# A change to a kernel

A Trainium2 kernel in raw Bass. Each change is traced through the code before it is run; then its result is given, and at the end why.

## The inputs

From the reference program:

~~~python
kernel_name = 'mk_gps_d1_gnn_r32_a1e355'
~~~

The reference program's inputs, by name, type and shape:

~~~text
x: float32 [3125, 256]
src: int32 [50000]
dst: int32 [50000]
edge_weight: float32 [50000]
L0_gnn_W: float32 [512, 256]
L0_gnn_b: float32 [256]
L0_mix_w_qkv: float32 [768, 256, 5]
L0_mix_bn_gamma: float32 [768]
L0_mix_bn_beta: float32 [768]
L0_mix_w_dw: float32 [768, 1, 5]
L0_mix_w_pw: float32 [768, 32, 1]
L0_mix_w_res: float32 [256, 512, 1]
L0_mix_b_res: float32 [256]
L0_ffn_Wr: float32 [256, 8]
L0_ffn_br: float32 [8]
L0_ffn_ln_g: float32 [8, 256]
L0_ffn_ln_b: float32 [8, 256]
L0_ffn_W1: float32 [8, 256, 1024]
L0_ffn_b1: float32 [8, 1024]
L0_ffn_W2: float32 [8, 1024, 256]
L0_ffn_b2: float32 [8, 256]
~~~

## The kernel

This version passes the check below. Parts that the changes do not touch are left out, as marked.

~~~python
from contextlib import ExitStack
import numpy as np
import concourse.bass as bass
from concourse import mybir
ALU = mybir.AluOpType
ACT = mybir.ActivationFunctionType
AX = mybir.AxisListType.X
F32 = mybir.dt.float32
BF16 = mybir.dt.bfloat16
F16 = mybir.dt.float16
I32 = mybir.dt.int32
I16 = mybir.dt.int16
ds = bass.ds
N, C, E = 3125, 256, 50000
T = 125
NT = N // T
EC = E // T
KC = 20
NK = EC // KC
GE = 32
NQ = GE
NF = 4
CODE = 0x1000
ROW = 0xFFF
TOP = 0x3000
LOW = 0x3FFF
EG = 8
BG = 128 // GE
KG = (KC * T + 2 * NT * (GE - 1)) // GE
assert NK * KC == EC and KG <= 128
GM = (EC * T + NT * (GE - 1)) // GE
EB = -(-GM // BG)
SB = -(-GM // EG)
EU = SB + NT - 1
EN = 2 * EU
UP = 228
RS = 8
RL = 3
BQ = 100
assert SB <= 2 * BQ and EU <= UP and UP % 12 == 0
SPARE = 2 * BQ * EG
MID = float(KG * GE // 2)
Q3 = 768
OC = Q3 // 128
NG = 16
TC = 500
NE, H = 8, 1024
TB = (2 * N + NE * 127) // 128
ZG = NE + 2
ZW = C + ZG
LA = [0, 3, 6, 9, 12, 13]
LN_ = 3
WIDE = 6
ROUND = 12582912.0
CEIL = 127.0 / 128 - 0.5 + 1.0 / 256
FLOOR = -0.5 + 1.0 / 256
SR = 8
YB = 5
AHEAD = 10
EARLY = 3
G0 = OC * 7
G1 = G0 + 9
GT = 16
GH = 6
SEG = NT + 3
def up(n):
    return (n - 1.0) / n - 0.5 + 0.5 / n
def down(n):
    return -0.5 + 0.5 / n
LN_EPS = 1e-5
MAXNORM = float(np.float32(1.0 - 1e-5))
REACH = float(np.arctanh(np.float64(MAXNORM)))
MIN_NORM = 1e-15
ATT_EPS = 1e-15
GR = 2 * RS
def need(eng, sem, count):
    if isinstance(count, int) and count <= 0:
        return
    eng.wait_ge(sem, count)
def over(eng, count, ring, body, ahead=0, peel=1):
    last = (count - ahead) // ring
    for t in range(min(peel * ring, count)):
        body(t, t % ring, t // ring)
    if last > peel:
        with eng.Fori(peel, last) as i:
            for s in range(ring):
                body(i * ring + s, s, i)
    for t in range(max(peel, last) * ring, count):
        body(t, t % ring, t // ring)
def tiles_to(k):
    return AHEAD + min((NT - AHEAD) * k // (NK - 1), NT - AHEAD)
def third(t):
    return (t + 1) // 3
def mark(seg):
    return G1 + (EU - GT - G1) * seg // SEG
def build(nc, io):
    with ExitStack() as ctx:
        def sb(name, shape, dt=F32):
            return ctx.enter_context(nc.sbuf_tensor(name, shape, dt))
        def sem(name):
            return ctx.enter_context(nc.semaphore(name))
        A = sb("arena_a", [128, OC * N])
        CC = sb("arena_c", [128, NT * C + 2 * N + GR * C])
        D = sb("arena_d", [128, 4 * H])
        ED = sb("arena_e", [128, 4 * H])
        X = sb("x", [128, NT, C])
# ... lines 107 to 110 left out
        small = sb("small", [128, 1500])
        bn = sb("bn", [128, 50 * OC])
        def cutter(area):
            at = [0]
            def cut(n, dt=F32):
                a = area[:, at[0]:at[0] + n]
                at[0] += n
                return a if dt == F32 else a.bitcast(dt)
            return cut
        HC = A[:, :].rearrange("p (j n) -> p j n", j=OC)
        W1 = A[:, 0:NE * 2 * H].rearrange("p (e k h) -> p e k h", e=NE, k=2)
        b2s = A[:, NE * 2 * H:NE * 2 * H + NE * C].rearrange("p (e c) -> p e c", e=NE)
        ACC = CC[0:T, 2 * N:2 * N + NT * C].rearrange("p (t c) -> p t c", t=NT)
        S = CC[:, 0:2 * N]
        HT = S.rearrange("p (k n) -> p k n", k=2)
        R = CC[:, NT * C + 2 * N:]
        ring = R.rearrange("p (g c) -> p g c", g=GR)
        W2 = CC[:, 0:NE * 8 * C].rearrange("p (e k c) -> p e k c", e=NE, k=8)
        cut = cutter(small)
        iota, ident, ones = [cut(128) for _ in range(3)]
        pcol = cut(1)
# ... lines 132 to 146 left out
        prod = A[0:T, 0:NT * EC // 2].bitcast(F16).rearrange("p (t c k) -> p t c k", t=NT, c=KC)
        cut = cutter(A[:, NT * EC // 2:])
        same = cut((KC - 1) * EC // 2, BF16)[0:T, :].rearrange("p (s n) -> p s n", s=KC - 1)
        tile_c = cut(EC // 2, BF16)[0:T, :]
        pc = cut(EC)[0:T, :]
        e_q = cut(EC // 2, BF16)[0:T, :]
        member = A[0:T, NT * EC:NT * EC + NT * EC // 2].bitcast(BF16).rearrange("p (t c k) -> p t c k", t=NT, c=KC)
        cut = cutter(A)
        hotq = [cut(NQ * KC // 2, BF16)[0:T, :].rearrange("p (a q c) -> p a q c", q=NQ, c=2) for _ in range(2)]
        hotf = [cut(NF * NQ * KC // 2, BF16)[0:T, :].rearrange("p (a n c) -> p a n c", n=NF * NQ, c=2) for _ in range(2)]
        cut = cutter(A[:, 15000:])
        src_i, dst_i = [cut(EC, I32)[0:T, :] for _ in range(2)]
        w_e, src_f, tile_f, e1 = [cut(EC)[0:T, :] for _ in range(4)]
        w_bits = w_e.bitcast(I32)
        zero = S[:, 3750:3750 + SPARE // BQ * GE * NF // 2]
        cut = cutter(A[:, 15000:])
        hotp = [cut(64 * KC, BF16)[0:T, :].rearrange("p (a n c) -> p a n c", n=128, c=4) for _ in range(2)]
        hb = [cut(C)[0:T, :] for _ in range(2)]
        ybuf = [cut(C)[0:T, :] for _ in range(2)] + [R[0:T, 2700 + C * s:2700 + C * s + C] for s in range(YB - 2)]
        cut = cutter(ED)
        field = cut(NF * EC // 2, BF16)[0:T, :].rearrange("p (f c) -> p f c", f=NF)
        iota_c = cut(128 * 4 // 2, BF16)[0:T, :].rearrange("p (n c) -> p n c", c=4)
        staged = cut(NK * GE * NF // 2)
        ebase = staged[0:T, 0:NT * NK // 2].bitcast(F16)
        stage = staged.bitcast(BF16).rearrange("p (k n) -> p k n", k=NK)
        didx = cut(NK, I32)
        keep_on = cut((NK - 1) * NT // 2 + 1, BF16)[:, 0:(NK - 1) * NT].rearrange("p (k t) -> p k t", t=NT)
        carry = [cut(GE * NF // 2, BF16)[0:NT, :] for _ in range(2)]
        gfirst_t = cut(NK)[0:NT, :]
        cut = cutter(ED[:, 3700:])
        trow, srow, nrow = [cut(n, I32) for n in (UP // 4, UP // 3, UP // 3)]
        cut = cutter(A[:, 11500:])
        iota_u, ubase, usb = [cut(UP) for _ in range(3)]
        ustep, ufrac, uneed = [cut(UP // 2, BF16)[0:NT, :] for _ in range(3)]
        usel = cut(UP, BF16).rearrange("p (q u) -> p q u", q=2)
        udiag = cut(3 * NT)[0:NT, :].rearrange("p (k t) -> p k t", k=3)
        ucol = cut(3)[0:NT, :]
        utile, uneed_f, upack = [cut(UP)[0:1, :] for _ in range(3)]
        place_hot = A[0:NT, 10000:10000 + NK * 64].bitcast(BF16).rearrange("p (k n) -> p k n", k=NK)
        cut = cutter(ED)
        recs_raw = cut(4 * 128 * NF // 2, BF16)[0:BQ, :].rearrange("p (q e f) -> p q e f", q=2, f=NF)
        wcols = cut(2 * UP)
        gix = cut(4 * BQ, I32)
        rowb = cut(UP, BF16)
        cut = cutter(ED)
        code = [cut(2 * UP, I32) for _ in range(2)]
        code += [a[:, 0:2 * UP].bitcast(I32) for a in (ED[:, 2108:2656], ED[:, 2656:3656])]
        cut = cutter(ED)
        hot = [cut(T * 4, BF16).rearrange("p (n c) -> p n c", c=8) for _ in range(2)]
        cut = cutter(ED[:, 2656:])
        sel = [cut(T) for _ in range(SR)]
        cut = cutter(R)
        cut(2 * EC)
        gcmp = cut(NK * NT).rearrange("p (k t) -> p k t", k=NK)
        in_tile, in_chunk = [cut(NT * NK) for _ in range(2)]
        assert 2 * EC + 3 * NK * NT <= 2700
        cut = cutter(R[:, GR * C - 256:])
        ident_b, tri_b, ones_b = [cut(64, BF16) for _ in range(3)]
        ident_h = cut(64, F16)
        cut = cutter(R)
        pa, pb = [cut(EC)[0:T, :] for _ in range(2)]
        cut = cutter(R)
        bits = [cut(EC, I32)[0:T, :] for _ in range(3)] + [w_bits]
        codes = [field[:, f, :].bitcast(I16) for f in range(NF)]
        e_p = bn[0:T, 40:40 + EC // 2].bitcast(BF16)
        cut = cutter(D)
        ng, gcum, gcum2, gfirst, koff, delta = [cut(NT * NK) for _ in range(6)]
        tot_b = cut(NT * NK // 2, BF16)[0:T, :]
        dest, over_, spare, keep = [cut(NK) for _ in range(4)]
        dumped = cut(NK)
        nblk, bcum = [cut(NT) for _ in range(2)]
        u3 = cut(3 * NT).rearrange("p (k t) -> p k t", k=3)
        ucum = cut(NT)
        cut = cutter(D)
        wq = cut(2 * Q3).rearrange("p (k c) -> p k c", k=2)
        bd = cut(OC * 128).rearrange("p (j c) -> p j c", j=OC)
        wres = cut(4 * C).rearrange("p (k c) -> p k c", k=4)
        bres = cut(C)[0:T, :]
        iota_g = D[:, 4096 - T * 4:4096].bitcast(BF16).rearrange("p (n c) -> p n c", c=8)
        cut = cutter(D)
        oT = [cut(500).rearrange("p (k n) -> p k n", k=4) for _ in range(2)]
        osq = cut(512)[0:T, :]
        cut = cutter(bn)
        dw, gamma, beta, bna, bnb, bnt = [cut(OC) for _ in range(6)]
        bst = cut(42 * OC).rearrange("p (j i k) -> p j i k", j=OC, i=7)
        bmv = cut(2 * OC).rearrange("p (j k) -> p j k", j=OC)
        cut = cutter(S)
        ab = [cut(2 * Q3)[0:T, :] for _ in range(2)]
        den = [cut(512)[0:T, :] for _ in range(2)]
        rden, vr = [cut(512)[0:T, :] for _ in range(2)]
        o = [cut(512)[0:T, :] for _ in range(2)]
        ksum = cut(NG)[0:T, :]
        cut = cutter(D)
        zT = [cut(2 * T).rearrange("p (k n) -> p k n", k=2) for _ in range(2)]
        cut = cutter(D)
        lists = [cut(LN_ * 256, BF16)[0:T, :].rearrange("p (a n c) -> p a n c", a=LN_, c=4) for _ in range(2)]
        owner = [cut(LN_ * 6 * TB, BF16)[0:T, :].rearrange("p (a f b c) -> p a f b c", a=LN_, f=3, c=4) for _ in range(2)]
# ... lines 244 to 246 left out
        emin = cut(NE)[0:T, :]
        cut = cutter(D)
        gel = [cut(H) for _ in range(2)]
        W1b = [a.rearrange("p (k h) -> p k h", k=2) for a in (D[:, 2 * H:4 * H], ED[:, 0:2 * H])]
        xsb = [ED[:, 2880 + ZW * s:2880 + ZW * s + ZW] for s in range(4)]
        cut = cutter(node)
        xeT = [cut(2 * 128).rearrange("p (k n) -> p k n", k=2) for _ in range(2)]
        ysb = [cut(C) for _ in range(2)]
        cut = cutter(ED)
        lg, oh1, oh2, cand, t1, t2 = [cut(200)[0:T, :].rearrange("p (t e) -> p t e", t=NT) for _ in range(6)]
        cs, pos, logit0 = [cut(200)[0:T, :] for _ in range(3)]
        m1, m2, i1, i2, e21, den1 = [cut(NT)[0:T, :] for _ in range(6)]
        sl = cut(2 * NT)[0:T, :].rearrange("p (t c) -> p t c", t=NT)
        bexp, bend, adj8 = [cut(NE)[0:T, :] for _ in range(3)]
        bcmp = cut(TB * NE)[0:1, :].rearrange("p (b e) -> p b e", b=TB)
        brow = cut(TB)[0:1, :]
        slot_b = sl.rearrange("p t c -> p (t c)")
        slot_f = cut(2 * NT)[0:T, :]
        wrap = cut(200)[0:T, :]
        msum_b = cut(100, BF16)[0:T, :]
        assert NE * 2 * H + NE * C <= OC * N
        cut = cutter(bn)
        fetch, home = [cut(TB, I32) for _ in range(2)]
        lcol, ocol = [cut(TB) for _ in range(2)]
        gates = sb("gates", [128, ZG * NT])[0:T, :].rearrange("p (t e) -> p t e", t=NT)
        rz, zbias = gates[:, :, NE], gates[:, :, NE + 1]
        wcol = cut(4)
        pone, ppad = [cut(1) for _ in range(2)]
        expert_row = CC[:, NE * 8 * C:NE * 8 * C + TB].bitcast(I32)
        ps = ctx.enter_context(nc.psum_tensor("ps", [128, 8, 512], F32))
        psf = ps[:, :, :].rearrange("p b n -> p (b n)")
        def unit_sums(u):
            return ps[0:T, 6 + u % 2, 0:C]
        ld_src, ld_edges, ld_w, ld_bd = sem("ld_src"), sem("ld_edges"), sem("ld_w"), sem("ld_bd")
        ld_x = [sem(f"ld_x{u}") for u in range(5)]
        ld_g = sem("ld_g")
        zeroed, bd_zeroed = sem("zeroed"), sem("bd_zeroed")
        filled = sem("filled")
        pool_c = sem("pool_c")
        dve_step, pool_step = sem("dve_step"), sem("pool_step")
        row_in = sem("row_in")
        row_out = sem("row_out")
        act_go = sem("act_go")
        mix_added, m_gb = sem("mixing_added"), sem("m_gb")
        mixed = sem("mixed")
        ft_ready, f2_ready = sem("ft_ready"), sem("f2_ready")
        e_tile, e_mem, e_pairs, e_field = sem("edge_tiles"), sem("edge_members"), sem("edge_pairs"), sem("edge_fields")
        e_part, e_read, e_place = sem("edge_partial_groups"), sem("edge_places_read"), sem("edge_first_places")
        e_left, e_carry = sem("edge_groups_left"), sem("edge_groups_carried")
        e_offs = sem("edge_offsets")
        e_bits = sem("edge_weight_bits")
        e_cnt, e_totb, e_pre = sem("edge_counts"), sem("edge_counts_copied"), sem("edge_prefixes")
        e_groups, e_small = sem("edge_groups"), sem("edge_tile_totals")
        e_prod, e_slot = sem("edge_products"), sem("edge_slots_summed")
        e_dest, e_hot, e_mm, e_stage = sem("edge_dest"), sem("edge_hot"), sem("edge_sort_mm"), sem("edge_staged")
        e_scat, e_tr, e_rec = sem("edge_scattered"), sem("edge_transposed"), sem("edge_records")
        u_steps, u_mm, u_rows = sem("unit_steps"), sem("unit_mm"), sem("unit_rows")
        landed, freed = sem("superblocks_landed"), sem("superblocks_free")
        ln_ready, hb_ready = sem("ln_ready"), sem("hb_ready")
        tp_done, tp_evac = sem("tp_done"), sem("tp_evac")
        y_mm, y_ready, acc_ready, acc_init = sem("y_mm"), sem("y_ready"), sem("acc_ready"), sem("acc_init")
        y_out = [sem(f"y_stored{k}") for k in range(YB)]
        qk_mm, qk_act, qk_dve = sem("qk_mm"), sem("qk_act"), sem("qk_dve")
        bn_ready, hc_ready, bd_ready = sem("bn_ready"), sem("hc_ready"), sem("bd_ready")
        p_h, p_s, a_h, a_s, a_root = sem("mix_h"), sem("mix_s"), sem("mix_h_out"), sem("mix_s_out"), sem("mix_root")
        v_eps, a_den, v_at = sem("mix_eps"), sem("mix_den"), sem("mix_attention")
        p_tr, a_oT, a_sq, p_ft, a_out = sem("mix_tr"), sem("mix_oT"), sem("mix_sq"), sem("mix_ft"), sem("mix_out")
        recs_in = sem("recs_in")
        gix_ready = sem("gix_ready")
        gth = [sem(f"gathered{k}") for k in range(GR)]
        hot_ready, selm, g_mm, g_acc = sem("selection_hot"), sem("selection_ready"), sem("g_mm"), sem("g_acc")
        n_x, n_v, n_p = sem("node_rows"), sem("node_stats"), sem("node_rows_of_pool")
        z_tr, z_T, z_lg = sem("z_tr"), sem("z_T"), sem("z_lg")
# ... lines 320 to 334 left out
        def _(sp):
# ... lines 336 to 352 left out
            for t in range(NT):
                sp.wait_ge(y_ready, t + 1)
                sp.dma_start(y_t[:, t, :], ybuf[t % YB]).then_inc(y_out[t % YB], 16)
                if t == AHEAD + 4:
# ... lines 357 to 361 left out
                    sp.dma_start(beta, io["bn_beta"]).then_inc(ld_w, 16)
                    sp.dma_start(wres, io["w_resT"].rearrange("(k p) c -> p k c", p=128)).then_inc(ld_w, 16)
                    sp.dma_start(bres, io["b_res"].partition_broadcast(T)).then_inc(ld_w, 16)
            sp.wait_ge(e_scat, 16 * NK)
# ... lines 366 to 368 left out
            for a in range(4):
                sp.dma_start(bd[32 * a:32 * a + 32, :, 32 * a:32 * a + 32],
                             io["w_pwT"].rearrange("k (j a c) -> k j a c", j=OC, a=4)[:, :, a, :]).then_inc(ld_bd, 16)
            def load_w2(e):
                sp.dma_start(W2[:, e, :, :], io["W2"][e]).then_inc(w2_in, 16)
            sp.wait_ge(u_rows, 1)
            left = {}
            for s in range(SB):
                d = s - (RS - RL)
                if d >= 0:
# ... lines 379 to 383 left out
                    sp.sem_inc(freed, 1)
                for b in range(2 * s, min(2 * s + 2, EB)):
                    sp.wait_ge(gth[b % GR], 16 * (b // GR + 1))
                sp.sem_inc(landed, 1)
# ... lines 388 to 414 left out
        def _(pool):
            P = nc.gpsimd
            count = [0]
            def chain(ins):
                count[0] += 1
                ins.then_inc(pool_step, 1)
                pool.wait_ge(pool_step, count[0])
# ... lines 422 to 471 left out
            for k in range(YB):
                pool.wait_ge(y_out[k], 16 * len(range(k, NT, YB)))
            pool.wait_ge(gix_ready, 1)
            for b in range(EB):
# ... lines 476 to 480 left out
                pool.indirect_dma_start(ring[:, b % GR, :], None, io["y_d"],
                                        bass.IndirectOffsetOnAxis(gix[:, at:at + 1], 0)).then_inc(gth[b % GR], 16)
            pool.wait_ge(g_acc, EU)
            pool.wait_ge(mixed, 1)
            for t in range(2, NT, 3):
# ... lines 486 to 495 left out
            def fetch_tokens(b):
                need(pool, m_xt, b - 3)
                need(pool, m_wc, b - 3)
                pool.indirect_dma_start(xsb[b % 4], None, io["z_d"],
                                        bass.IndirectOffsetOnAxis(fetch[:, b:b + 1], 0)).then_inc(xs_in[b % 4], 16)
# ... lines 501 to 513 left out
        def _(pe):
# ... lines 515 to 519 left out
            for d in range(1, KC):
                lo = NK * d if d > 1 else 0
                nc.tensor.matmul(ps[0:T, 3, lo:EC], ident_b[0:T, 0:T], same[:, d - 1, lo:EC], start=(d == 1), stop=False)
            pe.wait_ge(e_totb, 1)
# ... lines 524 to 526 left out
            def turn(t):
                pe.wait_ge(hb_ready, t + 1)
                need(pe, tp_evac, t - 1)
                for k in range(2):
                    mm = nc.tensor.transpose(ps[:, 4 - 2 * (t % 2), 128 * k:128 * k + T],
                                             hb[t % 2][:, 128 * k:128 * k + 128], ident[0:T, 0:T])
                mm.then_inc(tp_done, 1)
            def nodes(t):
                pe.wait_ge(tp_evac, t + 1)
                need(pe, y_ready, t - 2)
                need(pe, acc_ready, t - 2)
                for k in range(2):
                    mm = nc.tensor.matmul(ps[0:T, 5 + t % 3, :], HT[:, k, T * t:T * t + T], gnn2[:, k, :], start=(k == 0), stop=(k == 1))
                mm.then_inc(y_mm, 1)
            def tile(t):
                if t + 1 < NT:
                    turn(t + 1)
                nodes(t)
# ... lines 545 to 583 left out
            psb = psf[:, 0:256].bitcast(BF16)
            for q in range(2):
                for j in range(2):
                    at = 128 * (2 * q + j)
                    mm = nc.tensor.transpose(psb[:, at:at + BQ], recs_raw[:, q, 128 * j:128 * j + 128, 0], ident_b[0:BQ, 0:BQ])
            mm.then_inc(e_tr, 1)
            pe.wait_ge(u_rows, 1)
            pe.wait_ge(y_ready, NT)
            pe.wait_ge(acc_ready, NT)
            for f in range(NF):
                for j in range(2):
                    for q in range(2):
                        mm = nc.tensor.matmul(ps[:, (1, 2, 5, 6)[f], UP * j:UP * j + UP], recs_raw[:, q, 128 * j:128 * j + 128, f],
                                              usel[0:BQ, q, :], start=(q == 0), stop=(q == 1))
            mm.then_inc(e_tr, 1)
            pe.wait_ge(e_rec, 3)
            blocks = {}
            def sum_edges(u):
                if u % 3 == 0:
                    packed = pe.value_load(srow[0:1, u // 3:u // 3 + 1], min_val=0, max_val=2 ** 24 - 1)
                    for i in range(3):
                        blocks[u + i] = pe.compute_val((packed >> 8 * i) & 255)
                s = blocks.pop(u)
                at = nc.s_assert_within(pe.compute_val((s & (RS - 1)) * 2), 0, GR - 2,
                                        skip_runtime_bounds_check_because="three bits, doubled")
                pe.wait_ge(landed, pe.compute_val(s + 1))
                pe.wait_ge(selm, 2 * u + 2)
                need(pe, g_acc, u - 1)
                for j in range(2):
                    mm = nc.tensor.matmul(unit_sums(u), sel[(2 * u + j) % SR], ring[:, ds(at + j, 1), :].rearrange("p a c -> p (a c)"),
                                          start=(j == 0), stop=(j == 1))
                mm.then_inc(g_mm, 1)
            pe.wait_ge(ld_w, 16 * 11)
            def project(n):
                i, j = n // OC, n % OC
                w = min(TC, N - i * TC)
                need(pe, qk_act, n - OC + 1)
                for k in range(2):
                    mm = nc.tensor.matmul(ps[:, j, 0:w], wq[:, k, 128 * j:128 * j + 128], HT[:, k, i * TC:i * TC + w],
                                          start=(k == 0), stop=(k == 1))
                mm.then_inc(qk_mm, 1)
            for n in range(7 * OC):
                project(n)
                sum_edges(n)
            for u in range(G0, G1):
                sum_edges(u)
            def channel_rows(t):
                pe.wait_ge(hc_ready, OC)
                pe.wait_ge(qk_act, OC * 7)
                need(pe, a_h, t)
                for j in range(OC):
                    mm = nc.tensor.transpose(psf[0:T, 128 * j:128 * j + 128], HC[:, j, T * t:T * t + T], ident)
                mm.then_inc(p_h, 1)
            def channel_sums(t):
                pe.wait_ge(bd_ready, 1)
                need(pe, a_s, t)
                for j in range(OC):
                    mm = nc.tensor.matmul(psf[0:T, 1024 + 128 * j:1152 + 128 * j], HC[:, j, T * t:T * t + T], bd[:, j, :],
                                          start=True, stop=True)
                mm.then_inc(p_s, 1)
            def mix_transpose(t):
                pe.wait_ge(v_at, 5 * (t + 1))
                need(pe, a_oT, t)
                for k in range(4):
                    mm = nc.tensor.transpose(ps[:, 4, 128 * k:128 * k + T], o[t % 2][:, 128 * k:128 * k + 128], ident[0:T, 0:T])
                mm.then_inc(p_tr, 1)
            def mix_out(t):
                pe.wait_ge(a_oT, t + 1)
                need(pe, a_out, t)
                for k in range(4):
                    mm = nc.tensor.matmul(ps[0:T, 5, 0:C], oT[t % 2][:, k, :], wres[:, k, :],
                                          start=(k == 0), stop=(k == 3))
                mm.then_inc(p_ft, 1)
            for s in range(SEG):
                lo, hi = mark(s), mark(s + 1)
                cut4 = [lo + (hi - lo) * q // 4 for q in range(5)]
                if s < NT:
                    channel_rows(s)
                for b in range(cut4[0], cut4[1]):
                    sum_edges(b)
                if s < NT:
                    channel_sums(s)
                for b in range(cut4[1], cut4[2]):
                    sum_edges(b)
                if 2 <= s < NT + 2:
                    mix_transpose(s - 2)
                for b in range(cut4[2], cut4[3]):
                    sum_edges(b)
                if s >= 3:
                    mix_out(s - 3)
                for b in range(cut4[3], cut4[4]):
                    sum_edges(b)
            for u in range(EU - GT, EU):
                sum_edges(u)
            pe.wait_ge(g_acc, EU)
            def logits(t):
                pe.wait_ge(z_T, t + 1)
                for k in range(2):
                    mm = nc.tensor.matmul(ps[0:T, 7, NE * t:NE * (t + WIDE)], zT[t % 2][:, k, :],
                                          Wr[:, k, :].unsqueeze(1).to_broadcast([128, WIDE, NE]), start=(k == 0), stop=(k == 1))
                mm.then_inc(z_lg, 1)
            def token_transposes(t):
                if t % 3 == 2:
                    pe.wait_ge(n_p, third(t))
                else:
                    pe.wait_ge(n_x, t + 1 - third(t))
                need(pe, z_T, t - 1)
                for k in range(2):
                    mm = nc.tensor.transpose(ps[:, t % 2, 128 * k:128 * k + T], X[0:T, t, 128 * k:128 * k + 128], ident[0:T, 0:T])
                mm.then_inc(z_tr, 1)
# ... lines 694 to 702 left out
            nc.tensor.matmul(ps[0:T, 0, 0:200], late, msum_b, start=True, stop=True).then_inc(prefixed, 1)
            for g in range(len(LA) - 1):
                pe.wait_ge(l_hot, g + 1)
                pe.wait_ge(l_own, g + 1)
                pe.wait_ge(l_tile, g + 1)
                for i in range(4 * LA[g], min(4 * LA[g + 1], 2 * NT)):
                    a = i // 4 - LA[g]
                    mm = nc.tensor.matmul(ps[:, 2, 0:2 * TB], lists[g % 2][:, a, :, i % 4],
# ... lines 711 to 715 left out
            def ex_x(b, s, r):
                need(pe, m_xn, b + 1)
                need(pe, m_xe, 2 * b)
                for k in range(2):
                    mm = nc.tensor.transpose(ps[:, 6, 128 * k:128 * k + 128], xsb[s][:, 128 * k:128 * k + 128], ident)
                mm.then_inc(m_xt, 1)
            def ex_1(b, s):
                need(pe, m_xe, 2 * (b + 1))
                need(pe, m_w1, b + 1)
                need(pe, m_ge, b - 1)
                for j in range(8):
                    for k in range(2):
                        mm = nc.tensor.matmul(psf[:, 1024 * s + 128 * j:1024 * s + 128 * j + 128],
                                              W1b[s][:, k, 128 * j:128 * j + 128], xeT[s][:, k, :],
                                              start=(k == 0), stop=(k == 1))
                mm.then_inc(m_g1, 1)
            def ex_2(b, s, e):
                need(pe, m_ge, b + 1)
                need(pe, m_y, b - 1)
                out = ps[:, 4 + s, 0:C]
                for k in range(8):
                    mm = nc.tensor.matmul(out, gel[s][:, 128 * k:128 * k + 128], W2[:, ds(e, 1), k, :], start=(k == 0), stop=(k == 7))
                mm.then_inc(m_g2, 1)
            def expert_of(b):
                return pe.value_load(expert_row[0:1, ds(b, 1)], min_val=0, max_val=NE - 1)
            ex_x(0, 0, 0)
            def experts(b, s, r):
                ex_1(b, s % 2)
                if not isinstance(b, int) or b + 1 < TB:
                    ex_x(b + 1, (s + 1) % 4, r + (s + 1) // 4)
                if isinstance(b, int) and b == 1:
                    pe.wait_ge(w2_in, 16 * NE)
                if not isinstance(b, int) or b >= 1:
                    ex_2(b - 1, (s + 1) % 2, expert_of(b - 1))
# ... lines 750 to 752 left out
        def _(act):
# ... lines 754 to 763 left out
            def make_h(t):
                need(act, tp_done, t - 1)
                nc.scalar.activation(hb[t % 2], X[0:T, t, :], ACT.Identity, bias=hbias[:, t:t + 1],
                                     scale=scl[:, t:t + 1]).then_inc(hb_ready, 1)
            def turn_out(t):
                if t == 5:
                    act.wait_ge(filled, 16)
                act.wait_ge(tp_done, t + 1)
                nc.scalar.activation(HT[:, :, T * t:T * t + T],
                                     ps[:, 4 - 2 * (t % 2), 0:256].rearrange("p (k n) -> p k n", k=2)[:, :, 0:T],
                                     ACT.Copy).then_inc(tp_evac, 1)
            def nodes_out(t):
                act.wait_ge(y_mm, t + 1)
                need(act, y_out[t % YB], 16 * (t // YB))
                nc.scalar.activation(ybuf[t % YB], ps[0:T, 5 + t % 3, C:2 * C], ACT.Copy, scale=rs1[:, t:t + 1]).then_inc(y_ready, 1)
                nc.scalar.activation(ACC[:, t, :], ps[0:T, 5 + t % 3, 0:C], ACT.Copy, scale=rs1[:, t:t + 1]).then_inc(acc_ready, 1)
            def tile(t):
                if t + 2 < NT:
                    make_h(t + 2)
                if t + 1 < NT:
                    turn_out(t + 1)
                nodes_out(t)
            def stage_out(k):
                act.wait_ge(e_mm, k + 1)
                nc.scalar.activation(stage[:, k, :].rearrange("p (e f) -> p f e", f=NF),
                                     ps[:, k % 2, 0:NF * NQ].rearrange("p (f q) -> p f q", f=NF), ACT.Copy).then_inc(e_stage, 1)
            make_h(0)
            make_h(1)
            turn_out(0)
            for t in range(AHEAD):
                tile(t)
            def carry_out(k):
                act.wait_ge(e_left, k + 1)
                nc.scalar.activation(carry[k % 2].rearrange("p (f e) -> p f e", f=NF),
                                     ps[0:NT, 3, 0:NF * NQ].rearrange("p (e f) -> p f e", f=NF), ACT.Copy).then_inc(e_carry, 1)
            for k in range(NK):
                stage_out(k)
                for t in range(tiles_to(k), tiles_to(k + 1)):
                    tile(t)
                if k + 1 < NK:
                    carry_out(k)
            act.wait_ge(e_scat, 16 * NK)
            act.dma_start(recs_raw.rearrange("p q e f -> p q (e f)")[:, 1, :],
                          io["rec_d"][0:SPARE, :].rearrange("(q p g) n -> p q (g n)", q=2, p=BQ)[:, 1, :]).then_inc(recs_in, 16)
            act.wait_ge(gix_ready, 1)
            act.wait_ge(e_rec, 3)
            def select(b):
                if b >= EN:
                    return
                act.wait_ge(hot_ready, b // 8 + 1)
                need(act, g_mm, (b - SR) // 2 + 1)
                nc.scalar.activation(sel[b % SR], hot[b // 8 % 2][:, :, b % 8], ACT.Copy, scale=wcols[:, b:b + 1]).then_inc(selm, 1)
            def project_out(n):
                i, j = n // OC, n % OC
                w = min(TC, N - i * TC)
                act.wait_ge(qk_mm, n + 1)
                nc.scalar.activation(HC[:, j, i * TC:i * TC + w], ps[:, j, 0:w], ACT.Copy).then_inc(qk_act, 1)
            AH = 6
            for b in range(AH):
                select(b)
            for n in range(7 * OC):
                project_out(n)
                for b in range(2 * n, 2 * n + 2):
                    select(b + AH)
            act.wait_ge(row_in, 4)
            nc.scalar.activation(bnt, bnt, ACT.Sqrt).then_inc(row_out, 1)
            act.wait_ge(bn_ready, 1)
            for j in range(OC):
                nc.scalar.activation(HC[:, j, :], HC[:, j, :], ACT.Relu, bias=bnb[:, j:j + 1],
                                     scale=bna[:, j:j + 1]).then_inc(hc_ready, 1)
                for b in range(2 * G0 + 3 * j, 2 * G0 + 3 * j + 3):
                    select(b + AH)
            def rows_out(t):
                act.wait_ge(p_h, t + 1)
                need(act, v_at, 5 * (t - 1))
                h = psf[0:T, 0:Q3]
                nc.scalar.activation(ab[t % 2][:, 0:Q3], h, ACT.Copy)
                need(act, a_s, t)
                nc.scalar.activation(squares, h, ACT.Square, accum_out=sq_h[:, t:t + 1]).then_inc(a_h, 1)
            def sums_out(t):
                act.wait_ge(p_s, t + 1)
                s2 = psf[0:T, 1024:1024 + Q3]
                v_out = ab[t % 2][:, Q3:].rearrange("p (g c) -> p g c", g=8)
                v_in = s2.rearrange("p (g c) -> p g c", g=8)
                nc.scalar.activation(v_out[:, :, 0:64], v_in[:, :, 0:64], ACT.Relu)
                nc.scalar.activation(v_out[:, :, 64:96], v_in[:, :, 64:96], ACT.Copy)
                act.wait_ge(a_h, t + 1)
                nc.scalar.activation(squares, s2, ACT.Square, accum_out=sq_s[:, t:t + 1]).then_inc(a_s, 1)
                act.wait_ge(a_s, t + 1)
                nc.scalar.activation(root[:, t:t + 1], sq_h[:, t:t + 1], ACT.Sqrt, bias=sq_s[:, t:t + 1]).then_inc(a_root, 1)
            def denominators(t):
                act.wait_ge(v_eps, t + 1)
                nc.scalar.activation(den[t % 2].rearrange("p (g c) -> p g c", g=NG),
                                     ab[t % 2].rearrange("p (g c) -> p g c", g=NG)[:, :, 64:96], ACT.Identity,
                                     bias=epsc[:, t:t + 1]).then_inc(a_den, 1)
            def mix_copy(t):
                act.wait_ge(p_tr, t + 1)
                need(act, p_ft, t - 1)
                nc.scalar.activation(oT[t % 2], ps[:, 4, :].rearrange("p (k n) -> p k n", k=4)[:, :, 0:T], ACT.Copy).then_inc(a_oT, 1)
                need(act, a_sq, t)
                nc.scalar.activation(osq, o[t % 2], ACT.Square, accum_out=o2[:, t:t + 1]).then_inc(a_sq, 1)
            def mix_store(t):
                act.wait_ge(p_ft, t + 1)
                nc.scalar.activation(HC[0:T, 0:4, T * t:T * t + C // 4],
                                     ps[0:T, 5, 0:C].rearrange("p (q c) -> p q c", q=4), ACT.Copy).then_inc(a_out, 1)
            for s in range(SEG):
                lo, hi = mark(s), mark(s + 1)
                cut4 = [lo + (hi - lo) * q // 4 for q in range(5)]
                if 1 <= s < NT + 1:
                    denominators(s - 1)
                for b in range(2 * cut4[0], 2 * cut4[1]):
                    select(b + AH)
                if s < NT:
                    rows_out(s)
                for b in range(2 * cut4[1], 2 * cut4[2]):
                    select(b + AH)
                if s < NT:
                    sums_out(s)
                for b in range(2 * cut4[2], 2 * cut4[3]):
                    select(b + AH)
                if 2 <= s < NT + 2:
                    mix_copy(s - 2)
                for b in range(2 * cut4[3], 2 * cut4[4]):
                    select(b + AH)
                if s >= 3:
                    mix_store(s - 3)
            act.wait_ge(a_sq, NT)
            nc.scalar.activation(tmpa, o2, ACT.Sqrt).then_inc(row_out, 1)
            for t in range(NT):
                if t % 4 == 3:
                    for b in range(2 * (EU - GT + t // 4), 2 * (EU - GT + t // 4) + 2):
                        select(b + AH)
                act.wait_ge(ft_ready, t + 1)
                if t % 8 == 3:
# ... lines 898 to 904 left out
            nc.scalar.activation(tmpb, tmpa, ACT.Tanh).then_inc(row_out, 1)
            for b in range(2 * (EU - GT + GH) + AH, EN):
                select(b)
            for t in range(NT):
                act.wait_ge(z_tr, t + 1)
                need(act, z_lg, t - 1)
                nc.scalar.activation(zT[t % 2], ps[:, t % 2, 0:256].rearrange("p (k n) -> p k n", k=2)[:, :, 0:T], ACT.Copy).then_inc(z_T, 1)
                if t == NT - 2:
                    act.wait_ge(row_in, 6)
# ... lines 914 to 917 left out
            nc.scalar.activation(e21, e21, ACT.Exp).then_inc(row_out, 1)
            for g in range(len(LA) - 1):
                n = LA[g + 1] - LA[g]
                act.wait_ge(l_hot, g + 1)
                nc.scalar.activation(owner[g % 2][:, 0:n, 1, :, :], owner[g % 2][:, 0:n, 0, :, :], ACT.Copy, scale=pone[0:T, :]).then_inc(l_own, 1)
            def gelu(b, s, r):
                need(act, m_g1, b + 1)
                need(act, m_gb, 3 * (b + 1))
                need(act, m_g2, b - 1)
                for j in range(8):
                    ins = nc.scalar.activation(gel[s % 2][:, 128 * j:128 * j + 128],
                                               psf[:, 1024 * (s % 2) + 128 * j:1024 * (s % 2) + 128 * j + 128], ACT.Gelu,
                                               bias=b1c[s % 2][:, j:j + 1])
                ins.then_inc(m_ge, 1)
                if not isinstance(b, int) or b >= 1:
                    y_copy(b - 1, (s + 3) % 4)
            def y_copy(b, s):
                need(act, m_g2, b + 1)
                need(act, m_wc, b + 1)
                need(act, added, 16 * (b - 1))
                nc.scalar.activation(ysb[s % 2], ps[:, 4 + s % 2, 0:C], ACT.Copy, scale=wcol[:, s:s + 1]).then_inc(m_y, 1)
            over(act, TB, 4, gelu)
            y_copy(TB - 1, (TB - 1) % 4)
        @block.vector
        def _(v):
            V = nc.vector
            count = [0]
            def chain(ins):
                count[0] += 1
                ins.then_inc(dve_step, 1)
                v.wait_ge(dve_step, count[0])
# ... lines 949 to 980 left out
            def layer_aggr():
                chain(V.tensor_tensor(tmpa, stats[:, :, 2], stats[:, :, 5], ALU.add))
                V.tensor_tensor(mean_, stats[:, :, 1], stats[:, :, 4], ALU.add)
                chain(V.tensor_tensor(tmpb, stats[:, :, 1], stats[:, :, 4], ALU.subtract))
                chain(V.scalar_tensor_tensor(tmpb, tmpb, 0.25, tmpb, ALU.mult, ALU.mult))
                chain(V.tensor_scalar(mean_, mean_, 0.5, None, ALU.mult))
                chain(V.scalar_tensor_tensor(var_, tmpa, 1.0 / C, tmpb, ALU.mult, ALU.add))
# ... lines 988 to 1004 left out
            chain(V.tensor_scalar(nrm, tmpb, MIN_NORM, None, ALU.max))
            chain(V.tensor_scalar(tmpb, nrm, MAXNORM, None, ALU.min))
            V.tensor_scalar(cc_, tmpb, -1.0, 1.0, ALU.mult, ALU.add)
            chain(V.tensor_scalar(tmpa, tmpb, 1.0, None, ALU.add))
# ... lines 1009 to 1054 left out
            def slots(lo, hi):
                cols = slice(KC * lo, KC * hi)
                chain(V.tensor_scalar(pa.rearrange("p (k c) -> p k c", k=NK)[:, lo:hi, :],
                                      ps[0:T, 3, 0:EC].rearrange("p (c k) -> p k c", c=KC)[:, lo:hi, :], MID, None, ALU.add))
                chain(V.tensor_scalar(pb[:, cols], pa[:, cols], 1.0 / GE, down(GE), ALU.mult, ALU.add))
                chain(V.tensor_scalar(e_p[:, cols], pb[:, cols], ROUND, -ROUND, ALU.add, ALU.add))
                chain(V.scalar_tensor_tensor(e_q[:, cols], e_p[:, cols], -float(GE), pa[:, cols], ALU.mult, ALU.add))
# ... lines 1062 to 1075 left out
            def unit_rows():
                v.wait_ge(u_mm, 1)
                V.tensor_scalar(ubase, ps[:, 3, 0:UP], float(T), None, ALU.mult)
                V.tensor_scalar(utile, ps[0:1, 3, 0:UP], NT - 1.0, None, ALU.min)
                V.tensor_tensor(uneed_f, iota_u[0:1, :], ps[0:1, 4, 0:UP], ALU.add)
                chain(V.tensor_tensor(usb, iota_u, ps[:, 3, UP:2 * UP], ALU.subtract))
                chain(V.tensor_scalar(usb, usb, SB - 1.0, None, ALU.min))
                V.tensor_scalar(usel[:, 0, :], usb, pcol, None, ALU.is_equal)
                V.tensor_scalar(usel[:, 1, :], usb, pcol2, None, ALU.is_equal)
# ... lines 1085 to 1125 left out
            HB = NT // 2
            def bias(lo, hi):
                V.tensor_tensor(ACC[:, lo:hi, :], ACC[:, lo:hi, :], bg[0:T, :].unsqueeze(1).to_broadcast([T, hi - lo, C]),
                                ALU.add).then_inc(acc_init, 1)
# ... lines 1130 to 1139 left out
            def unpack(f):
                raw = ps[:, (1, 2, 5, 6)[f], 0:2 * UP].bitcast(I16).rearrange("p (n h) -> p n h", h=2)[:, :, 1]
                return V.tensor_scalar(code[f], raw, -float(CODE), 0.0, ALU.add, ALU.max)
            for f in (1, 0, 2):
                unpack(f)
# ... lines 1145 to 1154 left out
            def hots(n):
                if 8 * n >= EN:
                    return
                need(v, selm, min(8 * (n - 1), EN))
                V.tensor_tensor(hot[n % 2], rowb[:, 8 * n:8 * n + 8].unsqueeze(1).to_broadcast([128, T, 8]), iota_g,
                                ALU.is_equal).then_inc(hot_ready, 1)
# ... lines 1161 to 1165 left out
            def digits(u):
                if u % 4 or u >= EU:
                    return
                packed = v.value_load(trow[0:1, u // 4:u // 4 + 1], min_val=0, max_val=32 ** 4 - 1)
                for i in range(min(4, EU - u)):
                    rows[u + i] = v.compute_val((packed >> 5 * i) & 31)
            def add_sums(u):
# ... lines 1173 to 1178 left out
                v.wait_ge(g_mm, u + 1)
                need(v, g_acc, u)
                V.tensor_tensor(part, part, unit_sums(u), ALU.add).then_inc(g_acc, 1)
                digits(u + 1)
                if u % 4 == 1:
                    hots(u // 4 + 2)
            def project_stats(n):
                i, j = n // OC, n % OC
                w = min(TC, N - i * TC)
                v.wait_ge(qk_act, n + 1)
                V.bn_stats(bst[:, j, i, :], HC[:, j, i * TC:i * TC + w]).then_inc(qk_dve, 1)
            for n in range(7 * OC):
                if n >= 1:
                    project_stats(n - 1)
                if n == 2 * OC:
                    v.wait_ge(ld_w, 16 * 11)
                    v.wait_ge(ld_bd, 64)
                    for j in range(OC):
                        ins = V.tensor_scalar(bd[:, j, :], bd[:, j, :], dw[:, j:j + 1], None, ALU.mult)
                    ins.then_inc(bd_ready, 1)
                add_sums(n)
            project_stats(7 * OC - 1)
            v.wait_ge(qk_dve, OC * 7)
            for j in range(OC):
                ins = V.bn_aggr(bmv[:, j, :], bst[:, j, :, :].rearrange("p i k -> p (i k)"))
            chain(ins)
# ... lines 1205 to 1209 left out
            V.tensor_tensor(bnb, beta, bnb, ALU.subtract).then_inc(bn_ready, 1)
            for b in range(G0, G1):
                add_sums(b)
            def shrink(t):
                v.wait_ge(a_root, t + 1)
                V.tensor_scalar(epsc[:, t:t + 1], root[:, t:t + 1], ATT_EPS / REACH, ATT_EPS, ALU.mult, ALU.max).then_inc(v_eps, 1)
            def grouped(a):
                return a.rearrange("p (g c) -> p g c", g=NG)
            def key_sums(t):
                v.wait_ge(a_s, t + 1)
                need(v, v_at, 5 * t)
                V.tensor_reduce(ksum, grouped(ab[t % 2])[:, :, 32:64], AX, ALU.add).then_inc(v_at, 1)
            def inverses(t):
                v.wait_ge(a_den, t + 1)
                V.reciprocal(rden, den[t % 2]).then_inc(v_at, 1)
            def values(t):
                v.wait_ge(v_at, 5 * t + 2)
                V.tensor_tensor(grouped(vr), grouped(rden), grouped(ab[t % 2])[:, :, 64:96], ALU.mult).then_inc(v_at, 1)
            def queries(t):
                v.wait_ge(v_at, 5 * t + 3)
                V.tensor_tensor(grouped(rden), grouped(vr), grouped(ab[t % 2])[:, :, 0:32], ALU.mult).then_inc(v_at, 1)
            def products(t):
                v.wait_ge(v_at, 5 * t + 4)
                need(v, p_tr, t - 1)
                need(v, a_sq, t - 1)
                V.tensor_tensor(grouped(o[t % 2]), grouped(rden), ksum.unsqueeze(2).to_broadcast([T, NG, 32]), ALU.mult).then_inc(v_at, 1)
# ... lines 1236 to 1265 left out
            chain(V.reciprocal(tmpa, tmpa))
            chain(V.tensor_scalar(tmpa, tmpa, REACH, 1.0, ALU.mult, ALU.min))
            chain(V.tensor_tensor(cc_, cc_, tmpa, ALU.mult))
            v.wait_ge(a_out, NT)
            bres4 = bres.rearrange("p (q c) -> p q c", q=4)
            for t in range(NT):
# ... lines 1272 to 1281 left out
            chain(V.reciprocal(tmpa, tmpa))
            chain(V.tensor_scalar(tmpb, tmpb, MAXNORM, None, ALU.min))
            chain(V.tensor_tensor(tmpb, tmpb, tmpa, ALU.mult))
            v.wait_ge(ft_ready, NT)
# ... lines 1286 to 1293 left out
            for u in range(done + 1 + GH, EU):
                add_sums(u)
            v.wait_ge(g_acc, EU)
            def row_stats(t):
                if t % 3 == 2:
                    v.wait_ge(n_p, third(t))
                else:
                    v.wait_ge(n_x, t + 1 - third(t))
                V.bn_stats(stats[:, t, :], X[0:T, t, :]).then_inc(n_v, 1)
# ... lines 1303 to 1339 left out
            def best(values, m, idx, hot):
                chain(V.tensor_reduce(m, values, AX, ALU.max))
                chain(V.tensor_tensor(t1, values, m.unsqueeze(2).to_broadcast(lift), ALU.is_equal))
                chain(V.scalar_tensor_tensor(t1, t1, -100.0, eidx, ALU.mult, ALU.add))
                chain(V.tensor_reduce(idx, t1, AX, ALU.min))
                chain(V.tensor_tensor(hot, eneg, idx.unsqueeze(2).to_broadcast(lift), ALU.is_equal))
            best(lg, m1, i1, oh1)
# ... lines 1347 to 1372 left out
            def columns(a, g):
                n = LA[g + 1] - LA[g]
                return a[:, 4 * LA[g]:4 * LA[g + 1]].rearrange("p (a c) -> p a c", c=4).unsqueeze(2), n
            def slot_lists(g):
                need(v, l_mm, g - 1)
                sp_, n = columns(slot_p, g)
                V.tensor_tensor(lists[g % 2][:, 0:n, :, :], sp_.to_broadcast([T, n, 128, 4]),
                                iota_4.unsqueeze(1).to_broadcast([T, n, 128, 4]), ALU.is_equal)
                sq_, n = columns(slot_q, g)
                V.tensor_tensor(owner[g % 2][:, 0:n, 0, :, :], sq_.to_broadcast([T, n, TB, 4]),
                                iota_4[:, 0:TB, :].unsqueeze(1).to_broadcast([T, n, TB, 4]), ALU.is_equal).then_inc(l_hot, 1)
            def slot_tiles(g):
                v.wait_ge(l_hot, g + 1)
                tb_, n = columns(tile_b, g)
                V.tensor_tensor(owner[g % 2][:, 0:n, 2, :, :], owner[g % 2][:, 0:n, 0, :, :], tb_.to_broadcast([T, n, TB, 4]),
                                ALU.mult).then_inc(l_tile, 1)
            def gate_columns():
                v.wait_ge(row_out, 10)
                chain(V.tensor_scalar(den1, e21, 1.0, None, ALU.add))
                chain(V.reciprocal(wgt1, den1))
                V.tensor_tensor(wgt2, wgt1, e21, ALU.mult).then_inc(gate_w, 1)
            def block_experts():
                chain(V.tensor_tensor(bcmp, iota[0:1, 0:TB].unsqueeze(2).to_broadcast([1, TB, NE]),
                                      bend[0:1, :].unsqueeze(1).to_broadcast([1, TB, NE]), ALU.is_ge))
                chain(V.tensor_reduce(brow, bcmp, AX, ALU.add))
                chain(V.tensor_scalar(expert_row[0:1, :], brow, NE - 1.0, None, ALU.min))
                v.sem_inc(tok_slots, 1)
            for g in range(len(LA) - 1):
                slot_lists(g)
                slot_tiles(g)
                if g == 0:
                    gate_columns()
                if g == 2:
                    block_experts()
            v.wait_ge(l_mm, len(LA) - 1)
            chain(V.tensor_copy(ocol, ps[:, 2, 0:TB]))
            chain(V.scalar_tensor_tensor(lcol, ps[:, 2, TB:2 * TB], float(T), ocol, ALU.mult, ALU.add))
# ... lines 1410 to 1432 left out
            def add_bias(b, s):
                e = v.value_load(expert_row[0:1, ds(b, 1)], min_val=0, max_val=NE - 1)
                need(v, m_y, b + 1)
                V.scalar_tensor_tensor(ysb[s % 2], b2s[:, ds(e, 1), :].rearrange("p e c -> p (e c)"), wcol[:, s:s + 1], ysb[s % 2],
                                       ALU.mult, ALU.add).then_inc(m_bias, 1)
            def normalise(s, r):
                v.wait_ge(xs_in[s], 16 * (r + 1))
                V.tensor_scalar(xsb[s][:, 0:C], xsb[s][:, 0:C], xsb[s][:, C + NE:C + NE + 1], xsb[s][:, C + NE + 1:ZW],
                                ALU.mult, ALU.add).then_inc(m_xn, 1)
# ... lines 1442 to 1445 left out
            def expert_v(b, s, r):
                if not isinstance(b, int) or b + 1 < TB:
                    expert_in(b + 1, (s + 1) % 4)
                if not isinstance(b, int) or b + 2 < TB:
                    normalise((s + 2) % 4, r + (s + 2) // 4)
                if isinstance(b, int) and b == 1:
                    v.wait_ge(b_in, 16)
                if not isinstance(b, int) or b >= 1:
                    add_bias(b - 1, (s + 3) % 4)
            over(v, TB, 4, expert_v, ahead=2)
            add_bias(TB - 1, (TB - 1) % 4)
INPUTS = ["x", "src", "dst", "edge_weight", "gnn_W", "gnn_b", "w_qT", "bn_gamma", "bn_beta", "w_dw", "w_pwT",
          "w_resT", "b_res", "Wr", "br", "ln_gT", "ln_bT", "W1", "b1T", "W2", "b2"]
def kernel(x, src, dst, edge_weight, L0_gnn_W, L0_gnn_b, L0_mix_w_qkv, L0_mix_bn_gamma, L0_mix_bn_beta,
# ... lines 1460 to 1463 left out
    def by_chunk(a):
        return np.asarray(a).reshape(OC, 128).T
    values = [x, src, dst, edge_weight, L0_gnn_W, L0_gnn_b, np.asarray(L0_mix_w_qkv)[:, :, 2].T,
              by_chunk(L0_mix_bn_gamma), by_chunk(L0_mix_bn_beta), by_chunk(np.asarray(L0_mix_w_dw)[:, 0, 2]), np.asarray(L0_mix_w_pw)[:, :, 0].T,
# ... lines 1468 to 1472 left out
    for name, value in zip(INPUTS, values):
        a = np.ascontiguousarray(value)
        arrays["in_" + name] = a
        io[name] = nc.dram_tensor("in_" + name, a.shape, mybir.dt.from_np(a.dtype), kind="ExternalInput").ap()
    io["out"] = nc.dram_tensor("out", (N + 128, C), F32, kind="ExternalOutput").ap()
    io["y_d"] = nc.dram_tensor("y_d", (N, C), F32, kind="Internal").ap()
    io["rec_d"] = nc.dram_tensor("rec_d", (SPARE + NK * 128, GE * NF), BF16, kind="Internal").ap()
    io["z_d"] = nc.dram_tensor("z_d", (N, ZW), F32, kind="Internal").ap()
    build(nc, io)
    return run_bass_kernel_spmd(nc, [arrays], core_ids=[0]).results[0]["out"][0:N]
~~~

## The check

Each version is built for the chip and then run in the instruction-level simulator with its race detector on. The run must end, and the outputs must be finite and agree with the reference within bounds. A version can fail by a data race, a semaphore race, a deadlock, NaN or inf, wrong values, a read of memory that it has not written, or a refusal by the build. The simulator fills memory that was never written with NaN and refuses most reads of bytes that still belong to an earlier tile.

## Change 1, to the kernel above

~~~diff
--- before.py
+++ after.py
@@ -54,7 +54,8 @@
 ROUND = 12582912.0
 CEIL = 127.0 / 128 - 0.5 + 1.0 / 256
 FLOOR = -0.5 + 1.0 / 256
-SR = 8
+SR = 12
+SU = 4
 YB = 5
 AHEAD = 10
 EARLY = 3
@@ -194,7 +195,10 @@
         cut = cutter(ED)
         hot = [cut(T * 4, BF16).rearrange("p (n c) -> p n c", c=8) for _ in range(2)]
         cut = cutter(ED[:, 2656:])
-        sel = [cut(T) for _ in range(SR)]
+        sel = [cut(T) for _ in range(8)]
+        cut = cutter(ED[:, 2108:2656])
+        sel += [cut(T) for _ in range(4)]
+        assert len(sel) == SR
         cut = cutter(R)
         cut(2 * EC)
         gcmp = cut(NK * NT).rearrange("p (k t) -> p k t", k=NK)
@@ -276,7 +280,7 @@
         ps = ctx.enter_context(nc.psum_tensor("ps", [128, 8, 512], F32))
         psf = ps[:, :, :].rearrange("p b n -> p (b n)")
         def unit_sums(u):
-            return ps[0:T, 6 + u % 2, 0:C]
+            return ps[0:T, 6 + u % SU // 2, C * (u % 2):C * (u % 2) + C]
         ld_src, ld_edges, ld_w, ld_bd = sem("ld_src"), sem("ld_edges"), sem("ld_w"), sem("ld_bd")
         ld_x = [sem(f"ld_x{u}") for u in range(5)]
         ld_g = sem("ld_g")
@@ -608,7 +612,7 @@
                                         skip_runtime_bounds_check_because="three bits, doubled")
                 pe.wait_ge(landed, pe.compute_val(s + 1))
                 pe.wait_ge(selm, 2 * u + 2)
-                need(pe, g_acc, u - 1)
+                need(pe, g_acc, u - SU + 1)
                 for j in range(2):
                     mm = nc.tensor.matmul(unit_sums(u), sel[(2 * u + j) % SR], ring[:, ds(at + j, 1), :].rearrange("p a c -> p (a c)"),
                                           start=(j == 0), stop=(j == 1))
@@ -818,7 +822,7 @@
                 w = min(TC, N - i * TC)
                 act.wait_ge(qk_mm, n + 1)
                 nc.scalar.activation(HC[:, j, i * TC:i * TC + w], ps[:, j, 0:w], ACT.Copy).then_inc(qk_act, 1)
-            AH = 6
+            AH = 8
             for b in range(AH):
                 select(b)
             for n in range(7 * OC):
~~~

### Trace

1. The hunks, in order.
- SR goes from 8 to 12 and SU = 4 is new: the depth of the `sel` ring and the number of places for sums.
- `sel` keeps eight tiles at ED 2656 on and gains four at ED 2108:2656, with an assert on the length.
- `unit_sums(u)` moves from bank 6 + u % 2, columns 0:C, to bank 6 + u % SU // 2, columns C * (u % 2) on.
- The PE's wait on `g_acc` goes from u - 1 to u - SU + 1.
- AH goes from 6 to 8: ScalarE's lead in `select`.

2. Space and shapes of `sel`. T = 125, so eight tiles take 2656..3656 and four take 2108..2608, inside the 548 columns of that slice. In the same arena `recs_raw` takes 1024 columns, `wcols` 456 (to 1480), `gix` 400 (to 1880) and `rowb` 228 (to 2108). The new tiles start exactly where `rowb` ends. `hot` takes 0..1000. The list has 12 entries, so the assert holds.

3. Do the new tiles overwrite something live? `code[2]` is ED 2108..2564, under tiles 8 to 11. ScalarE runs `act.wait_ge(e_rec, 3)` before any select, but the DVE lines that read `code[2]` and raise `e_rec` are left out. The old ring already lay over `code[3]`, whose last read the same wait must cover. Whether `code[2]` is also finished by then cannot be read here; nothing is charged to it.

4. Ring reuse in `sel`. `select(b)` writes `sel[b % SR]` after `need(act, g_mm, (b - SR) // 2 + 1)`. For b = 8 the count is -1 and for b = 11 it is 0: no wait, first use of the tile. For b = 12 it is 1: tile 0 was last read by unit 0 (b = 0), whose matmul raises `g_mm` to 1. For b = 100 it is 45: tile 4 held b = 88 of unit 44, which is finished when `g_mm` is 45. The PE reads `sel[(2 * u + j) % SR]` after `selm` >= 2u + 2. These agree.

5. Does AH = 8 hang the first phase? Before the loop, selects 0..7 need `hot_ready` 1. At n = 0 selects 8 and 9 need `hot_ready` 2, whose first issue is in left-out lines. At n = 4, select 16 needs hots(2), which the DVE issues in add_sums(1) and which needs `selm` >= 8, already given. add_sums(1) needs `g_mm` 2, hence `selm` 4. At n = 41, selects 90 and 91 need hots(11) from add_sums(37), which needs only `selm` 76. The relu part reaches b = 109, hots(13), from add_sums(45) in G0..G1, after `bn_ready`. No cycle in these. The DVE's order in the segments is left out, so that part stays unjudged. The tail ranges begin at 2 * (EU - GT) + AH and end at EN without a gap; `select` returns at b >= EN.

6. Where do the sums lie now? C = 256. Python evaluates u % 4 // 2: unit 0 gets bank 6, columns 0..255; unit 1 bank 6, columns 256..511; unit 2 bank 7, 0..255; unit 3 bank 7, 256..511; unit 4 bank 6, 0..255 again. Each output is within one 2 KiB bank.

7. Can a place be overwritten before it is added? Unit 4 waits for `g_acc` >= 1, so unit 0 is read. Unit 100 waits for 97, which covers unit 96 at its place; unit 222 waits for 219, covering 218. By bytes the reuse is right.

8. Does the accumulation survive two units in one bank? The first matmul of unit 1 has start, which clears the written-bits of the whole bank. Unit 0's two matmuls were issued before, and the PE's matmuls complete in order. Unit 0's data stays, since only bits are cleared. Then unit 1's j = 1 adds to its own columns. No sum is lost this way.

9. May the PE write a bank while the DVE reads it? The PSUM page of the Trainium skill states that two engines on one bank and quadrant at the same time collide even with disjoint columns, with wrong reads or an error, and that guarding has to go by bank. Before the change, unit u + 1 went to the other bank, and unit u + 2 waited for `g_acc` >= u + 1. Now take u = 0. Its second matmul raises `g_mm` to 1, and the DVE passes `v.wait_ge(g_mm, u + 1)` and runs `V.tensor_tensor(part, part, unit_sums(u), ALU.add)`, reading bank 6, partitions 0..124, columns 0..255. The PE goes on to project(1) and sum_edges(1).

10. Which waits stand before unit 1's matmul? `need(pe, g_acc, u - SU + 1)` has count -2, so nothing is waited for. `landed` comes from SP after the gathers; it does not follow unit 0's add. `selm` >= 4 is already met by selects 0..7, done before ScalarE's loop, on hots issued before any add. In project(1), `need(pe, qk_act, n - OC + 1)` is need(-4), again none. So nothing orders unit 1's write to bank 6 with the DVE's read of bank 6.

11. Is it so for later trips? Unit 101 (bank 6, upper half) waits for `g_acc` >= 98, while the DVE may be reading unit 100 (bank 6, lower half). Its `selm` 204 can be reached ahead of that add, since `select(203)` asks for `g_mm` 96 and hots(25), from add_sums(93). Every odd unit shares a bank with the one just finished. Even units conflict too: unit 4 writes bank 6 when `g_acc` is 1, while unit 1 may be under read there. The fault is repeated through all 223 units.

12. Could the left-out lines of add_sums order it? They are in front of the DVE's wait on `g_mm`. They cannot make the PE wait, as the PE's printed waits in sum_edges are complete. The conflict stands.

13. Other users of banks 6 and 7: `logits` and the expert stage come after `pe.wait_ge(g_acc, EU)`; `mix_transpose` and `mix_out` use 4 and 5; rows and sums use 0 to 3. No new overlap there.

14. Weighing. The values by address, the `sel` ring and the bits come out right, and the printed semaphores show no hang. The fault met first is the PE's write of unit 1 into bank 6 beside the DVE's unordered read of unit 0 in the same bank and partitions. The overlay of `code[2]` is only an open possibility. The forecast is a data race of the PSUM bank kind.

Verdict before the run: it fails with a data race (chance of passing: 8 in 100).

### Result

The version failed with a data race.

~~~text
PsumBankConflict: PSUM bank conflict (core 0): DVE READ(ps) and the earlier PE WRITE(ps) both use PSUM bank 6, partitions 0-31, and nothing orders them: the earlier instruction is PE instruction #635 and engine DVE is only synchronized with PE instructions through #631.
Prior Instruction I-5857 :  PE Matmult out=[dt.float32@ps_set+3328:[[4096, 125], [1, 256]]] in=[dt.float32@arena_c_set:R[PE_tmp_5855][[16746, 128], [1, 256]], dt.float32@arena_e_set+3031:[[4096, 128], [1, 125]]] start_tensor_calc=False stop_tensor_calc=True tile_size=(128, 128) tile_position=(0, 0)  update:S[g_mm]++1
Current Instruction I-18938 : DVE TensorTensor wait:S[g_mm]>=1 out=[dt.float32@arena_c_set:R[DVE_tmp_18935][[16746, 125], [1, 256]]] in=[dt.float32@arena_c_set:R[DVE_tmp_18935][[16746, 125], [1, 256]], dt.float32@ps_set+3072:[[4096, 125], [1, 256]]] op=AluOpType.add  update:S[g_acc]++1
~~~

## Trying a fix

Steps 9 and 10 found this fault. PE #635, at ps+3328, is unit 1's last matmul in the upper half of bank 6. The DVE read at ps+3072 is unit 0's half, and `g_mm` >= 1 orders it only through #631. The projection fills banks 0 to 5, so while it runs sums have two banks and, with each add waiting only for its own unit, two safe places.

~~~diff
--- before.py
+++ after.py
@@ -56,5 +56,5 @@
 FLOOR = -0.5 + 1.0 / 256
 SR = 12
-SU = 4
+SU = 2
 YB = 5
 AHEAD = 10
@@ -281,5 +281,5 @@
         psf = ps[:, :, :].rearrange("p b n -> p (b n)")
         def unit_sums(u):
-            return ps[0:T, 6 + u % SU // 2, C * (u % 2):C * (u % 2) + C]
+            return ps[0:T, 6 + u % SU, 0:C]
         ld_src, ld_edges, ld_w, ld_bd = sem("ld_src"), sem("ld_edges"), sem("ld_w"), sem("ld_bd")
         ld_x = [sem(f"ld_x{u}") for u in range(5)]
~~~

Unit 1 goes to bank 7, and unit u returns to the bank of unit u - 2 only after `g_acc` >= u - 1, so a bank is never written beside its own add. The twelve `sel` tiles and the lead of 8 stay. Two risks rest on left-out lines: a late read of `code[2]` under tiles 8 to 11, and the DVE's order in the segments against the longer lead. Both seem less likely than a pass. Chance of passing: 76 in 100.

The patched version passed the check.

The run confirms that two banks, with the wait at `u - 1`, close the conflict; the patched version was not run on a chip. The patch cures the fault but gives up the two extra places for sums and the longer PE lead. `unit_sums` and the PE's wait are back where they stood before the change; the twelve `sel` tiles and the lead of 8 are what remains of it. The forecast's two risks were guesses at left-out lines.

## Why change 1 failed

The PSUM page of the Trainium skill gives the rule: two engines on one bank and quadrant at the same time collide even at disjoint columns. It measured wrong reads and status 1004 on trn2, so on a chip the sums could come out wrong wherever the two accesses overlap in time (this kernel on a chip: not run). Before the change, consecutive units alternated banks, and the wait at `u - 1` covered each bank's reuse.

The trace in hindsight. The forecast was right. Steps 9, 10 and 11 decided it.

Step 5 is false in one place: "hots(11) from add_sums(37), which needs only `selm` 76". The wait on `g_mm` 38 does need 76, but `hots(11)` itself waits for min(8 * 10, EN) = 80. Selects 0 to 79 come before 90 in any case, so the no-cycle finding holds.

Step 13's list of other users of banks 6 and 7 is incomplete: `nodes` writes banks 5 to 7, and the record matmuls before the units write bank 6. The PE's waits on `y_ready`, `acc_ready` and `e_rec` stand in front of the first unit, and this change leaves them as they were.

Step 3 left the overlay of `code[2]` open because of left-out lines. The patched version keeps those four tiles and the lead of 8 and passed, which settles both for the simulator only. Step 10's "hots issued before any add" and its claim about `landed` rest partly on left-out lines.

To carry over. When PSUM results are packed two to a bank, check the order of accesses per bank and quadrant, not per column range: a PE write and another engine's access to the same bank and quadrant must be ordered, one way or the other, even where their columns are disjoint.
